# A change to a kernel

A Trainium2 kernel in raw Bass. Each change is traced through the code before it is run; then its result is given, and at the end why.

## The inputs

From the reference program:

~~~python
kernel_name = 'mk_recurrent_d1_jaxref_r8_0e30f8'
~~~

The reference program's inputs, by name, type and shape:

~~~text
L0_attn_x: float32 [4, 512, 256]
L0_attn_Wq: float32 [256, 128]
L0_attn_Wk: float32 [256, 128]
L0_attn_Wkg1: float32 [256, 16]
L0_attn_Wkg2: float32 [16, 128]
L0_attn_bkg2: float32 [128]
L0_attn_Wv: float32 [256, 256]
L0_attn_Wg: float32 [256, 256]
L0_attn_bg: float32 [256]
L0_attn_Wo: float32 [256, 256]
L0_attn_ln1_w: float32 [256]
L0_attn_ln2_w: float32 [256]
L0_attn_W1: float32 [256, 704]
L0_attn_W3: float32 [256, 704]
L0_attn_W2: float32 [704, 256]
L0_ffn_router_w: float32 [16, 256]
L0_ffn_expert_bias: float32 [16]
L0_ffn_gate_proj: float32 [16, 256, 224]
L0_ffn_up_proj: float32 [16, 256, 224]
L0_ffn_down_proj: float32 [16, 224, 256]
~~~

## The kernel

This version passes the check below. Parts that the changes do not touch are left out, as marked.

~~~python
from contextlib import ExitStack
import concourse.bass as bass
from concourse import mybir
F32 = mybir.dt.float32
F32R = mybir.dt.float32r
F16 = mybir.dt.float16
I32 = mybir.dt.int32
U32 = mybir.dt.uint32
ALU = mybir.AluOpType
ACT = mybir.ActivationFunctionType
AX = mybir.AxisListType
P = 128
EPS = 1e-5
SEED_OF_NEG_HALF = 0x5F3759DF - 0x400000 - 0x40000000
ROOT_STEPS = 8
def sem_chain(eng, sem, base, per=0, it=0, between=None):
    count = [base]
    def step(ins):
        if ins is None:
            return count[0]
        count[0] += 1
        ins.then_inc(sem, 1)
        if between:
            between()
        eng.wait_ge(sem, it * per + count[0])
        return count[0]
    return step
def build_block(nc, x, Wq, Wk, Wkg1, Wkg2, bkg2, Wv, Wg, bg, Wo, ln1_w, ln2_w, W1, W3, W2,
                router_w, expert_bias, gate_proj, up_proj, down_proj, out):
    B, L, D = x.shape
    T = B * L
    NT = T // P
    TPB = L // P
    KC = D // P
    E, _, I = gate_proj.shape
# ... lines 36 to 38 left out
    H = 16
    KD = QK // H
    HD = D // H
    DH = HD // KC
    KS = float(HD) ** -0.5
# ... lines 44 to 49 left out
    PAIR = 2
# ... lines 51 to 53 left out
    ROW = D + 2 + E
    SCALE_C, TOKEN_C, WEIGHT_C = D, D + 1, D + 2
    HK = I // 2
    IC = 2
    assert QK == P and D == 2 * P and B * H * KD * HD == 4 * P * HD and L == 512
    QC, KCOL, ZC, VC, GC = 0, QK, 2 * QK, 3 * QK, 3 * QK + D
    WA = 3 * QK + 2 * D
    FT = [(c * P, min(P, F - c * P)) for c in range((F + P - 1) // P)]
    NF = len(FT)
# ... lines 63 to 65 left out
    HP = [slice(0, P)] * (NF - 1) + [slice(REST, P)]
    xr = x.rearrange("b l d -> (b l) d").rearrange("(t p) d -> p t d", p=P)
    outr = out.rearrange("b l d -> (b l) d").rearrange("(t p) d -> p t d", p=P)
    v_dram = nc.dram_tensor("v_scratch", (B, HD, H, L), F32, kind="Internal").ap()
    rows_dram = nc.dram_tensor("rows_scratch", (SLOTS, ROW), F32, kind="Internal").ap()
    y_dram = [nc.dram_tensor(f"y_scratch{i}", (T + P, D), F32, kind="Internal").ap() for i in range(2)]
    with ExitStack() as ctx:
        def sem(name):
            return ctx.enter_context(nc.semaphore(name))
        def sb(name, shape, dt, scope=ctx):
            return scope.enter_context(nc.sbuf_tensor(name, shape, dt))
        xn = sb("xn", [P, NT, D], F32)
        zrow = sb("zrow", [P, PAIR, ROW], F32)
# ... lines 79 to 84 stand in the diff
        before16 = sb("before16", [P, P], F16)
        sumk = sb("sumk", [P, 2 * P - H], F32)
        head_i = sb("head_i", [P, H], I32)
        head_m = sb("head_m", [P, H], I32)
        restart = sb("restart", [P, NT, E], F32)
# ... lines 90 to 111 left out
        att = ExitStack()
        q_sb = sb("q_sb", [P, T], F32, att)
        k_sb = sb("k_sb", [P, T], F32, att)
        a_sb = sb("a_sb", [P, T], F32, att)
        vrep = sb("vrep", [P, 2, 2, L], F32, att)
        kv = sb("kv", [P, 2, 2, L], F32, att)
        st = sb("st", [P, 2, 2, L], F32, att)
        qs = sb("qs", [P, 2, 2, L], F32, att)
        sb("fill1", [P, KC * 2 * I], F32, att)
        g_sb = sb("g_sb", [P, KC, T], F32, att)
        wo = sb("wo", [P, KC, D], F32, att)
        w13 = sb("w13", [P, 2, KC, 2 * F], F16, att)
        w2 = sb("w2", [P, NF, D], F32, att)
        pre = ExitStack()
        w_a = sb("w_a", [P, 2, KC, WA], F16, pre)
        rw = sb("rw", [P, 2, KC, E], F16, pre)
# ... lines 128 to 132 left out
        rw_raw = sb("rw_raw", [E, D], F32, pre1)
        wv_mean = sb("wv_mean", [P, KC, H], F32, pre1)
# ... lines 135 to 144 left out
        M16 = rsb("M16", dt=F16)
# ... lines 146 to 151 left out
        base = rsb("base", (P, E))
# ... lines 153 to 157 left out
        an2T = sb("an2T", [P, 2, KC, L], F16, att)
        sg = sb("sg", [P, 2, L], F32, att)
        h_mlp = sb("h_mlp", [P, NF, L], F32, att)
        sb("fill_rt", [P, 256], F32, att)
        rows = sb("rows", [P, NT, ROW], F32, att)
        oT = sb("oT", [P, KC, L], F32, att)
        pre2 = ExitStack()
        anT = sb("anT", [P, 2, 2, KC, L], F16, pre2)
        vt = sb("vt", [P, 2, L], F32, pre2)
# ... lines 167 to 173 stand in the diff
        ghead = [sb(f"ghead{i}", [P, TPB * H], F32, att) for i in range(3)]
        grow = [sb(f"grow{i}", [P, TPB], F32, att) for i in range(4)]
        att.close()
        UN = 16
        w_gu_f = sb("w_gu", [P, E + 1, KC * 2 * I], F32)
        w_gu = w_gu_f[:, :, :].bitcast(F16).rearrange("p e (a c n) -> p e a c n", a=2, c=KC)
        gu_raw = w_gu_f[:, :, :].rearrange("p e (c n) -> p e c n", c=KC)
        X = sb("X", [P, UN, ROW], F32)
        sb("fill2", [P, KC * T + KC * D - UN * ROW], F32)
        xT = sb("xT", [P, 2, 2, KC, P], F16)
        y = sb("y", [P, UN, D], F32)
# ... lines 185 to 187 left out
        xback_f = sb("xback", [P, NT, D], F32)
        wd = sb("wd", [HK, E, IC, D], F32)
        sum_f = w_gu_f[:, :, :].rearrange("p e n -> p (e n)")
        turn_ps = ctx.enter_context(nc.psum_tensor("turn_ps", [P, 2, 512], F32))
        mm_ps = ctx.enter_context(nc.psum_tensor("mm_ps", [P, 4, 512], F32))
        sum_ps = ctx.enter_context(nc.psum_tensor("sum_ps", [P, 2, 512], F32))
        PS = T0, T1 = [turn_ps[:, i, :] for i in range(2)]
# ... lines 195 to 200 stand in the diff
            const_pool const_dve x_in0 x_in1 x_in2 x_in3 wqk_in wv_in wg_in wz_in ln1_in bz_in bg_in late_in stats ln_chain ln_ready
            an_ready anhi_ready anlo_ready xn_ready wk1_t wk1_copied wz_ready rw_t wprep_act wprep_dve w13_in
# ... lines 203 to 209 stand in the diff
            silu_ready tile_chain tiles_named fin_mul out_ready out_done""".split()}
        y_out = [s["y_out0"], s["y_out1"]]
        x_in = [sem(f"row_in{i}") for i in range(UN)]
        raw_in = [sem(f"raw_in{i}") for i in range(E // 2)]
        vr_in = [s["vr_in0"], s["vr_in1"]]
        vt_out = [s["vt_out0"], s["vt_out1"]]
        def rsqrt_of_neg_half(step, r, neg_half_v, t):
            step(nc.vector.tensor_scalar(r.bitcast(I32), neg_half_v.bitcast(I32), -0.5, float(SEED_OF_NEG_HALF), ALU.mult, ALU.add))
            step(nc.vector.tensor_tensor(t, r, r, ALU.mult))
            step(nc.vector.tensor_tensor(t, t, neg_half_v, ALU.mult))
            step(nc.vector.scalar_tensor_tensor(out=t, in0=t, scalar=5.0 / 3.0, in1=t, op0=ALU.add, op1=ALU.mult))
            step(nc.vector.scalar_tensor_tensor(out=r, in0=t, scalar=1.25, in1=r, op0=ALU.add, op1=ALU.mult))
            step(nc.vector.tensor_tensor(t, r, r, ALU.mult))
            step(nc.vector.scalar_tensor_tensor(out=t, in0=t, scalar=3.375, in1=neg_half_v, op0=ALU.mult, op1=ALU.mult))
            return nc.vector.scalar_tensor_tensor(out=r, in0=t, scalar=2.25, in1=r, op0=ALU.add, op1=ALU.mult)
        xq = [s[f"x_in{c}"] for c in range(B)]
        WK1p = M[0][0:R, 0:KC * P].rearrange("p (c n) -> p c n", c=KC)
        RWp = O0[:, 0:KC * E].rearrange("p (c n) -> p c n", c=KC)
# ... lines 228 to 234 left out
        def dh_view(c, part, col):
            return w_a[:, part, c, col:col + D].rearrange("p (d h) -> p d h", d=HD)
        def dh_raw(c, col):
            return wa_raw[:, c, col:col + D].rearrange("p (h d) -> p d h", d=HD)
# ... lines 239 to 250 left out
            return p + 1 if i == G0_OUT and p < B - 1 else None
        def triple(pe, out_ap, pairs):
            for n, (lhsT, rhs) in enumerate(pairs):
                last = nc.tensor.matmul(out_ap, lhsT, rhs, start=(n == 0), stop=(n == len(pairs) - 1))
# ... lines 255 to 262 stand in the diff
        pair_bc = lambda ap: ap.rearrange("p (a l) -> p a l", a=1).to_broadcast((P, 2, L))
        QUARTER = P // 4
        PER = QUARTER // H
        def value_dim(u, j):
            n = 2 * u + j
            return n // DH * DH + n % 4 * PER + n % DH // 4
        def wait(eng, sem_, value):
            if not isinstance(value, int) or value > 0:
                eng.wait_ge(sem_, value)
        MLP_FROM = U - 1
        def turns(eng, step_fn):
            batch = lambda i: i if 0 <= i < B else None
            for it in range(1, B + 2):
                for u in range(U if it <= B else MLP_FROM):
                    c, m = (it - 1, u - MLP_FROM) if u >= MLP_FROM else (it - 2, u + U - MLP_FROM)
                    step_fn(batch(it), batch(it - 1), batch(c), m, u, (it - B) * U + u)
        head4 = lambda ap: ap.rearrange("p (t h) -> p t h", t=TPB)
# ... lines 280 to 288 left out
        ysum = [sum_f[:, c * TPP * D:(c + 1) * TPP * D] for c in range(PIECES)]
        ysum2 = [sum_f[:, (PIECES + c) * TPP * D:(PIECES + c + 1) * TPP * D] for c in range(PIECES)]
# ... lines 291 to 295 left out
        assert experts_at(U + MLP_FROM - 1)[-1] == E - 1
        block = ctx.enter_context(nc.Block())
        @block.sync
        def _(sp):
            def load_x(c):
                sp.dma_start(xn[:, c * TPB:(c + 1) * TPB, :], xr[:, c * TPB:(c + 1) * TPB, :]).then_inc(xq[c], 16)
            load_x(0)
            sp.dma_start(wa_raw[:, :, VC:VC + D], Wv.rearrange("(c p) n -> p c n", p=P)).then_inc(s["wv_in"], 16)
            for w, col in ((Wq, QC), (Wk, KCOL)):
                sp.dma_start(wa_raw[:, :, col:col + QK], w.rearrange("(c p) n -> p c n", p=P)).then_inc(s["wqk_in"], 16)
            sp.dma_start(wa_raw[:, :, GC:GC + D], Wg.rearrange("(c p) n -> p c n", p=P)).then_inc(s["wg_in"], 16)
# ... lines 307 to 309 left out
            with nc.allow_non_contiguous_dma(reason="a few hundred numbers"):
                sp.dma_start(bz[:, :], strided(bkg2, 0, [[1, KD], [KD, H], [1, 1]])).then_inc(s["bz_in"], 16)
                for c in range(KC):
                    sp.dma_start(bgT[:, c:c + 1], strided(bg, c * DH, [[1, DH], [HD, H], [1, 1]])).then_inc(s["bg_in"], 16)
# ... lines 314 to 323 left out
            for c in range(KC):
                sp.dma_start(wo[:, c, :], bass.AP(tensor=Wo.tensor, offset=Wo.offset + c * DH * D,
                                                      ap=[[D, DH], [HD * D, H], [1, D]])).then_inc(s["wo_in"], 16)
# ... lines 327 to 335 left out
            def load_values(b, u):
                if u % 4 == 0:
                    sp.wait_ge(vt_out[u // 4], 16 * (b + 2))
                if b > 0 or u >= 2:
                    sp.wait_ge(s["kv_ready"], b * U + (u + 1))
                for j in range(2):
                    src = v_dram[bass.ds(b, 1), value_dim(u, j)].rearrange("b h l -> (b h) l")
                    sp.dma_start(vrep[:, u % 2, j, :], bass.AP(tensor=src.tensor, offset=src.offset,
                                                               ap=[[0, KD], [L, H], [1, L]])).then_inc(vr_in[u % 2], 16)
# ... lines 345 to 355 left out
            for u in range(U):
                load_values((u + 2) // U, (u + 2) % U)
# ... lines 358 to 360 left out
                fill_rows(1 if u < U - 2 else 2)
            for b in range(1, B):
                for u in range(2 if b == 1 else 0, U):
                    load_values(b, u)
                    fill_rows(2)
            sp.wait_ge(s["gla_used"], U * B + 2)
            sp.wait_ge(s["y_zero"], 16 * U)
            def load_gate_up(e):
                for i, w in enumerate((gate_proj, up_proj)):
# ... lines 370 to 375 stand in the diff
                             down_proj[e0:e1].rearrange("e (i p) d -> p (e i) d", p=HK)).then_inc(s["wd_in"], 16)
            def load_rows(g, u):
                sp.dma_start(X[:, u, :], rows_dram[bass.ds((g * UN + u) * P, P), :]).then_inc(x_in[u], 16)
            sp.wait_ge(s["tpn_ready"], KC * B)
# ... lines 380 to 383 left out
            sp.wait_ge(s["gu_ready"], 2 * NF * B)
# ... lines 385 to 410 left out
        def _(pool):
            step = sem_chain(pool, s["pool_chain"], 0)
            step(nc.gpsimd.memset(zrow[:, :, :], 0.0))
            nc.gpsimd.iota(zero_token.bitcast(I32), pattern=[[1, PAIR], [0, 1]], base=0,
                           channel_multiplier=PAIR).then_inc(s["zero_slot"], 1)
            step(nc.gpsimd.iota(rows[:, :, TOKEN_C:TOKEN_C + 1].bitcast(U32), pattern=[[P, NT], [0, 1]], base=0,
                                channel_multiplier=1))
            for m in (ident, ident16):
                step(nc.gpsimd.memset(m[:, :], 0.0))
                step(nc.gpsimd.affine_select(out=m[:, :], in_=m[:, :], compare_op=ALU.not_equal, fill=1.0, base=0,
                                             pattern=[[-1, P]], channel_multiplier=1))
            step(nc.gpsimd.memset(ones16[:, :], 1.0))
            step(nc.gpsimd.affine_select(out=before16[:, :], in_=ones16[:, :], compare_op=ALU.is_gt, fill=0.0, base=0,
                                         pattern=[[1, P]], channel_multiplier=-1))
            step(nc.gpsimd.iota(head_i[:, :], pattern=[[-1, H]], base=H, channel_multiplier=1))
            step(nc.gpsimd.memset(sumk[:, :], 0.0))
# ... lines 427 to 429 left out
            step(nc.gpsimd.iota(steps128[:, :, :], pattern=[[0, E], [P, NT]], base=0, channel_multiplier=0,
                                allow_small_or_imprecise_dtypes=True))
            nc.gpsimd.iota(tile_no[:, :], pattern=[[0, 1]], base=0, channel_multiplier=1,
                           allow_small_or_imprecise_dtypes=True).then_inc(s["const_pool"], 1)
            def normed_rows(t):
                nc.gpsimd.tensor_scalar(rows[:, t, 0:D], xn[:, t, :], rsq[:, 1, t:t + 1], shift[:, 1, t:t + 1], ALU.mult,
                                        ALU.add).then_inc(s["an_ready"], 1)
            def decay_sum(p):
                pool.wait_ge(s["z_ready"], p + 1)
                nc.gpsimd.tensor_tensor(zr[:, :], zr[:, :], ze[:, :], ALU.add).then_inc(s["zs_ready"], 1)
            pool.wait_ge(s["ln_ready"], 1)
            for t in range(TPB):
                normed_rows(t)
            pool.wait_ge(s["ln_ready"], 2)
# ... lines 444 to 449 stand in the diff
                pool.sem_inc(s["pool_turn"], 1)
                nc.gpsimd.tensor_tensor(qs[:, u % 2, :, :], st[:, u % 2, :, :], pair_bc(q_sb[:, TOK(a)]),
                                        ALU.mult).then_inc(s["qs_ready"], 1)
            def mlp_weights(c, part):
# ... lines 454 to 458 left out
                if part == 2:
                    step(nc.gpsimd.tensor_tensor(w13[:, 1, c, :], raw, w13[:, 0, c, :], ALU.subtract))
            pool.sem_inc(s["qs_ready"], 2)
            pool.wait_ge(s["evac_act"], ACT_NTH[Q_OUT])
            for u in range(U):
# ... lines 464 to 466 left out
                if u < 2:
                    for t in range((u + 2) * TPB, (u + 3) * TPB):
# ... lines 469 to 483 left out
                        rows[:, t, :], None).then_inc(s["scatter"], 16)
            def step_fn(a, b, c, m, u, n):
                if a is not None:
                    if u == 0:
# ... lines 488 to 495 stand in the diff
                    pool.wait_ge(s["zero_fill"], 16 * FILLS)
                if b == 0 and u >= SCATTER_FROM:
                    scatter(FIRST_SCATTERS[u - SCATTER_FROM])
                if b:
                    scatter(SCATTERS[u])
            turns(pool, step_fn)
            pool.wait_ge(s["pool_turn"], U * B)
            pool.wait_ge(s["scatter"], 16 * NT * TOP)
            pool.sem_inc(s["y_slots"], UN)
            pool.wait_ge(s["y_zero"], 16 * U)
            def add_out(g, u):
                pool.wait_ge(s["ye_ready"], g * UN + (u + 3))
                wait(pool, y_out[u % 2], g * (16 * UN // 2) + 16 * (u // 2))
                pool.sem_inc(s["y_slots"], 1)
                nc.gpsimd.indirect_dma_start(
                    y_dram[u % 2], bass.IndirectOffsetOnAxis(ap=X[:, u, TOKEN_C:TOKEN_C + 1].bitcast(U32), axis=0),
                    y[:, u, :], None, compute_op=ALU.add).then_inc(y_out[u % 2], 16)
# ... lines 513 to 520 left out
        def _(act):
            chain = sem_chain(act, s["act_chain"], 0)
# ... lines 523 to 530 left out
            for c in range(KC):
                nc.scalar.activation(qk_view(w_a[:, 0, c, QC:QC + 2 * QK]), qk_raw(c), ACT.Copy,
                                     scale=ln1[:, c:c + 1]).then_inc(s["wprep_act"], 1)
            act.wait_ge(s["wz_ready"], 1)
            for c in range(KC):
                nc.scalar.activation(hk_view(w_a[:, 0, c, ZC:ZC + QK], False), hk_view(Zp[:, c, :], True), ACT.Copy,
                                     scale=ln1[:, c:c + 1]).then_inc(s["wprep_act"], 1)
            act.wait_ge(s["wv_ready"], 1)
            for c in range(KC):
                nc.scalar.activation(dh_view(c, 0, VC), dh_raw(c, VC), ACT.Copy,
                                     scale=ln1[:, c:c + 1]).then_inc(s["wprep_act"], 1)
            def router_high():
                act.wait_ge(s["rw_t"], 1)
                nc.scalar.activation(rw[:, 0, :, :], RWp, ACT.Copy).then_inc(s["wprep_act"], 1)
            def gate_weights():
                act.wait_ge(s["wg_in"], 16)
                for c in range(KC):
                    nc.scalar.activation(dh_view(c, 0, GC), dh_raw(c, GC), ACT.Copy,
# ... lines 549 to 553 left out
            def high_rows(p):
                for c in range(KC):
# ... lines 556 to 558 left out
                    nc.scalar.activation(anT[:, p % 2, 0, c, :], PS[c], ACT.Copy).then_inc(s["anhi_ready"], 1)
            def decay(p):
                act.wait_ge(s["zs_ready"], p + 1)
                nc.scalar.activation(A_BANK if p == 0 else a_sb[:, TOK(p)], zr[:, :], ACT.Exp,
                                     scale=-1.0 / NORMALIZER).then_inc(s["a_bank"] if p == 0 else s["a_ready"], 1)
            def take_out(p, i):
# ... lines 565 to 569 left out
                if i in (V0_OUT, V1_OUT):
                    c = i - V0_OUT
                    act.wait_ge(vt_out[c], 16 * (p + 1))
                    nc.scalar.activation(vt[:, c, :], bank_of(p, i), ACT.Copy).then_inc(s["vt_ready"], 1)
# ... lines 574 to 580 left out
                if i == K_OUT and p == 0:
                    nc.scalar.activation(K_BANK, bank_of(p, i), ACT.Copy).then_inc(s["evac_act"], 1)
                if i == K_OUT and p > 0:
                    nc.scalar.activation(k_sb[:, TOK(p)], bank_of(p, i), ACT.Copy).then_inc(s["evac_act"], 1)
                if i == Q_OUT:
                    nc.scalar.activation(q_sb[:, TOK(p)], bank_of(p, i), ACT.Copy).then_inc(s["evac_act"], 1)
                if i in (G0_OUT, G1_OUT):
                    c = i - G0_OUT
                    nc.scalar.activation(g_sb[:, c, TOK(p)], bank_of(p, i), ACT.Identity,
                                         bias=bgT[:, c:c + 1]).then_inc(s["evac_act"], 1)
# ... lines 591 to 598 stand in the diff
            router_high()
            take_out(0, V0_OUT)
            gate_weights()
            act.wait_ge(s["bz_neg"], 1)
            act.wait_ge(s["bg_in"], 16 * KC)
# ... lines 604 to 607 left out
            for u in range(U):
# ... lines 609 to 620 left out
            def next_banks(a):
                act.wait_ge(s["kv_ready"], (a + 1) * U + 2)
                fill_bank(K_BANK, k_sb, a + 1, "k_bank")
                act.wait_ge(s["st_ready"], (a + 1) * 2 * U + 4)
                fill_bank(A_BANK, a_sb, a + 1, "a_bank")
# ... lines 626 to 632 left out
            def rows_high(g, u):
# ... lines 634 to 636 left out
                nc.scalar.activation(xT[:, u % 2, 0, :, :].rearrange("p c n -> p (c n)"), PS[u % 2][:, 0:KC * P],
                                     ACT.Copy).then_inc(s["xh_ready"], 1)
            def gate_silu(c, m):
                act.wait_ge(s["gu_ready"], c * 2 * NF + (2 * m + 1))
                act.wait_ge(s["hf_ready"], c * NF + (m + 1))
                nc.scalar.activation(sg[HP[m], m % 2, :], M[2 * m % NBANK][0:FT[m][1], :], ACT.Silu).then_inc(s["sg_ready"], 1)
            def step_fn(a, b, c, m, u, n):
# ... lines 644 to 659 stand in the diff
                        nc.scalar.activation(gs[:, :, :], g_sb[:, :, TOK(b)], ACT.Silu).then_inc(s["gs_ready"], 1)
                    if u == 5:
                        for t in range(TPB):
                            if t % 2 == 0:
                                act.wait_ge(s["xb_ready"], b * 2 + (t // 2 + 1))
                                act.sem_inc(s["act_turn"], 1)
                            nc.scalar.activation(on[:, t, :], xn[:, TILES(b, t, 1), :].rearrange("p a d -> p (a d)"), ACT.Square,
                                                 accum_out=grow[3][:, t:t + 1]).then_inc(s["ms_ready"], 1)
                    if u == 6:
                        act.wait_ge(s["row_rstd"], b + 1)
                        wait(act, s["tpn_ready"], b * KC)
                        act.sem_inc(s["act_turn"], 1)
                        for t in range(TPB):
                            nc.scalar.activation(an2[:, t, :], xn[:, TILES(b, t, 1), :].rearrange("p a d -> p (a d)"), ACT.Copy,
                                                 scale=grow[1][:, t:t + 1]).then_inc(s["an2_ready"], 1)
                if a is not None and u == U - 1 and a + 1 < B:
                    next_banks(a)
                if b is not None and u == 6:
                    for i in range(KC):
                        act.wait_ge(s["tpn_ready"], b * KC + (i + 1))
# ... lines 680 to 685 stand in the diff
                    rows_high(0, 0)
                    rows_high(0, 1)
                for e in experts_at(n):
                    act.wait_ge(raw_in[e // 2], 64)
                    wait(act, s["ew_ready"], e)
                    nc.scalar.activation(w_gu[:, e, 0, :, :], gu_raw[:, e + 1, :, :], ACT.Copy).then_inc(s["ewh_ready"], 1)
            turns(act, step_fn)
            act.wait_ge(s["act_turn"], 4 * B)
# ... lines 694 to 696 left out
            def tile_silu(g, u):
# ... lines 698 to 700 left out
                nc.scalar.activation(sl[:, u % 2, :], M[u % 2][:, 0:I], ACT.Silu, scale=X[:, u, SCALE_C:SCALE_C + 1])\
                    .then_inc(s["sl_ready"], 1)
            def tile_rest(g, u):
# ... lines 704 to 706 left out
                nc.scalar.activation(hT[:, u % 2, :, :], M[2 + u % 2][0:HK, 0:IC * P].rearrange("p (i n) -> p i n", i=IC),
                                     ACT.Copy).then_inc(s["he_ready"], 1)
            def tile_out(g, u):
# ... lines 710 to 714 left out
                nc.scalar.activation(y[:, u, :], sum_ps[:, u % 2, 0:D], ACT.Copy, scale=X[:, u, bass.ds(e + WEIGHT_C, 1)])\
                    .then_inc(s["ye_ready"], 1)
            def tiles(g, first, last):
                for u in range(LAST_U + 1 if last else UN):
# ... lines 719 to 725 left out
                    elif not first:
# ... lines 727 to 740 left out
        def _(dve):
# ... lines 742 to 773 left out
            nc.vector.tensor_reduce(wv_mean[:, :, :], wv, AX.X, ALU.add).then_inc(s["wv_mean"], 1)
            dve.wait_ge(s["wv_mean"], 1)
            nc.vector.tensor_scalar(wv_mean[:, :, :], wv_mean[:, :, :], -1.0 / HD, None, ALU.mult).then_inc(s["wv_mean"], 1)
            dve.wait_ge(s["wv_mean"], 2)
            nc.vector.tensor_tensor(wv, wv, wv_mean[:, :, :].rearrange("p c (h a) -> p c h a", a=1)
                                    .to_broadcast((P, KC, H, HD)), ALU.add).then_inc(s["wv_ready"], 1)
            dve.wait_ge(s["ln1_in"], 16)
            def qk_low(w):
                for c in range(KC):
                    dve.wait_ge(s["wprep_act"], c + 1)
                    nc.vector.scalar_tensor_tensor(out=qk_view(w_a[:, 1, c, QC:QC + 2 * QK])[:, w], in0=qk_raw(c)[:, w],
                                                   scalar=ln1[:, c:c + 1], in1=qk_view(w_a[:, 0, c, QC:QC + 2 * QK])[:, w],
                                                   op0=ALU.mult, op1=ALU.subtract).then_inc(s["wprep_dve"], 1)
            def dh_low(col, before):
                for c in range(KC):
                    dve.wait_ge(s["wprep_act"], before + c + 1)
                    nc.vector.scalar_tensor_tensor(out=dh_view(c, 1, col), in0=dh_raw(c, col), scalar=ln1[:, c:c + 1],
                                                   in1=dh_view(c, 0, col),
                                                   op0=ALU.mult, op1=ALU.subtract).then_inc(s["wprep_dve"], 1)
            def decay_low():
                dve.wait_ge(s["wprep_act"], 2 * KC)
                for c in range(KC):
                    nc.vector.scalar_tensor_tensor(out=hk_view(w_a[:, 1, c, ZC:ZC + QK], False), in0=hk_view(Zp[:, c, :], True),
                                                   scalar=ln1[:, c:c + 1], in1=hk_view(w_a[:, 0, c, ZC:ZC + QK], False),
                                                   op0=ALU.mult, op1=ALU.subtract).then_inc(s["wprep_dve"], 1)
            def router_low():
                dve.wait_ge(s["wprep_act"], 3 * KC + 1)
                nc.vector.tensor_tensor(rw[:, 1, :, :], RWp, rw[:, 0, :, :], ALU.subtract).then_inc(s["wprep_dve"], 1)
            def low_rows(p):
                for c in range(KC):
                    dve.wait_ge(s["anhi_ready"], p * KC + (c + 1))
                    nc.vector.tensor_tensor(anT[:, p % 2, 1, c, :], PS[c], anT[:, p % 2, 0, c, :],
                                            ALU.subtract).then_inc(s["anlo_ready"], 1)
# ... lines 807 to 832 left out
            nc.vector.tensor_scalar(sumk[:, P - H:P], head_m[:, :], 0.0, KS, ALU.is_equal, ALU.mult).then_inc(s["const_dve"], 1)
# ... lines 834 to 837 left out
            dve.sem_inc(s["kv_ready"], 2)
            dve.sem_inc(s["st_ready"], 4)
            def recurrence(a, u):
                r = u % 2
                dve.wait_ge(vr_in[r], a * 16 * U + 32 * (u // 2 + 1))
                dve.wait_ge(s["st_ready"], a * 2 * U + (2 * u + 2))
                if u == 0 and a == 0:
                    dve.wait_ge(s["evac_act"], ACT_NTH[K_OUT])
                if u == 0 and a > 0:
                    dve.wait_ge(s["k_bank"], a)
                nc.vector.tensor_tensor(kv[:, r, :, :], vrep[:, r, :, :], pair_bc(K_BANK),
                                        ALU.mult).then_inc(s["kv_ready"], 1)
                yield
                dve.wait_ge(s["kv_ready"], a * U + (u + 3))
                dve.wait_ge(s["qs_ready"], a * U + (u + 1))
                if u == 0:
                    dve.wait_ge(s["a_bank"], a + 1)
                for j in range(2):
                    nc.vector.tensor_tensor_scan(st[:, r, j, :], A_BANK, kv[:, r, j, :], 0.0,
                                                 ALU.mult, ALU.add).then_inc(s["st_ready"], 1)
# ... lines 858 to 897 left out
            nc.vector.tensor_tensor(prod[:, :, :], lg[:, :, :], m8[:, :, 0:1].to_broadcast((P, NT, E)),
                                    ALU.subtract).then_inc(s["ex_in"], 1)
# ... lines 900 to 928 left out
            step(nc.vector.tensor_tensor(slot[:, :, :], CUM, inc[:, :, :].rearrange("p e t -> p t e"), ALU.add))
            step(nc.vector.tensor_tensor(slot[:, :, :], slot[:, :, :],
                                         base[:, :].rearrange("p (a e) -> p a e", a=1).to_broadcast((P, NT, E)), ALU.add))
# ... lines 932 to 935 left out
            nc.vector.tensor_scalar(slot_u[:, :, :], s8[:, :, 0:TOP], -1.0, None, ALU.add).then_inc(s["route_ready"], 1)
            def own_tiles():
                step = sem_chain(dve, s["tile_chain"], 0)
                step(nc.vector.tensor_tensor(owner[:, :], ntc[:, :], tile_no[:, :].to_broadcast((P, E)), ALU.is_le))
                step(nc.vector.tensor_reduce(own[:, :], owner[:, :], AX.X, ALU.add))
# ... lines 941 to 951 left out
            def split_low(n):
                for e in experts_at(n):
                    dve.wait_ge(s["ewh_ready"], e + 1)
                    nc.vector.tensor_tensor(w_gu[:, e, 1, :, :], gu_raw[:, e + 1, :, :], w_gu[:, e, 0, :, :],
                                            ALU.subtract).then_inc(s["ew_ready"], 1)
            dve.sem_inc(s["xe_ready"], 2)
            def rows_out(g, u):
                dve.wait_ge(s["xh_ready"], g * UN + (u + 3))
                nc.vector.tensor_tensor(xT[:, u % 2, 1, :, :].rearrange("p c n -> p (c n)"), PS[u % 2][:, 0:KC * P],
                                        xT[:, u % 2, 0, :, :].rearrange("p c n -> p (c n)"), ALU.subtract).then_inc(s["xe_ready"], 1)
            def gated(c, m):
                up = M[(2 * m + 1) % NBANK] if m < NF - 1 else M[2 * m % NBANK]
                dve.wait_ge(s["sg_ready"], c * NF + (m + 1))
                dve.wait_ge(s["gu_ready"], c * 2 * NF + (2 * m + 2))
                if m == 0:
                    dve.wait_ge(s["w2_ready"], c * 2 + 2)
                nc.vector.tensor_tensor(h_mlp[HP[m], m, :], up[HP[m], :], sg[HP[m], m % 2, :],
                                        ALU.mult).then_inc(s["hf_ready"], 1)
            AHEAD = {0: (0, 1), 1: (2,), 2: (3,), 3: ()}
            def add_mlp(c):
                for i in range(2):
                    dve.wait_ge(s["w2_ready"], c * 2 + (i + 3))
                    xt = xn[:, TILES(c, 2 * i, 2), :].rearrange("p t d -> p (t d)")
                    nc.vector.tensor_tensor(xt, M[(2 * NF - 1 + i) % NBANK], xt, ALU.add).then_inc(s["xc_ready"], 1)
            def step_fn(a, b, c, m, u, n):
                if a == 1 and u < BESIDE:
                    pass
                elif a is not None:
# ... lines 980 to 985 stand in the diff
                    own_tiles()
                if b == B - 1 and u == 2:
                    name_tiles()
# ... lines 989 to 1001 stand in the diff
                                ghead[1][:, 2 * i * H:(2 * i + 2) * H].rearrange("p (t a h) -> p t a h", t=2, a=1)
                                .to_broadcast((P, 2, HD, H)), ALU.mult).then_inc(s["on_ready"], 1)
                    if u == 5:
                        for i in range(2):
                            dve.wait_ge(s["wo_ready"], b * 2 + (i + 1))
                            xt = xn[:, TILES(b, 2 * i, 2), :].rearrange("p t d -> p (t d)")
                            nc.vector.tensor_tensor(xt, PS[i], xt, ALU.add).then_inc(s["xb_ready"], 1)
                    if u == 5:
                        chain = sem_chain(dve, s["row_dve"], 0, ROOT_STEPS, b)
                        dve.wait_ge(s["ms_ready"], b * 4 + 4)
# ... lines 1012 to 1024 stand in the diff
                    for i in range(2):
                        dve.wait_ge(s["tpb_ready"], b * 2 + (i + 1))
                        nc.vector.tensor_tensor(gs[:, i, :], PS[i], gs[:, i, :], ALU.mult).then_inc(s["og_ready"], 1)
                if c == B - 1 and m == U - 1:
# ... lines 1029 to 1035 left out
            def hidden(g, u):
                dve.wait_ge(s["sl_ready"], g * UN + (u + 1))
                dve.wait_ge(s["ht_ready"], g * UN + (u + 1))
                nc.vector.scalar_tensor_tensor(out=h[:, u % 2, :], in0=M[u % 2][:, I:2 * I], scalar=X[:, u, SCALE_C:SCALE_C + 1],
# ... lines 1040 to 1051 left out
            for c in range(PIECES):
# ... lines 1053 to 1056 left out
                nc.vector.tensor_tensor(ysum[c], ysum[c], xback[c], ALU.add).then_inc(s["out_ready"], 1)
        @block.tensor
        def _(pe):
            pe.wait_ge(s["const_pool"], 1)
            pe.wait_ge(s["wz_in"], 48)
            for c in range(KC):
                last = nc.tensor.transpose(WK1p[:, c, :], wk1[:, c, :], ident[:, :])
            last.then_inc(s["wk1_t"], 1)
            for c in range(KC):
                last = nc.tensor.transpose(RWp[:, c, :], rw_raw[:, c * P:(c + 1) * P], ident[0:E, 0:E])
# ... lines 1067 to 1071 left out
            pe.sem_inc(s["gla_used"], 2)
            pe.sem_inc(s["w2_ready"], 2)
            def turn_rows(p):
                wait(pe, s["anlo_ready"], p * KC)
                for t in range(TPB):
                    pe.wait_ge(s["an_ready"], p * TPB + (t + 1))
# ... lines 1078 to 1104 left out
            def read_out(a, u):
                pe.wait_ge(s["qs_ready"], a * U + (u + 3))
                if u % 4 == 0:
                    pe.wait_ge(s["oT_evac"], a * 2 + (u // 4 + 2))
# ... lines 1109 to 1113 left out
                last.then_inc(s["gla_used"], 1)
# ... lines 1115 to 1119 left out
            for u in range(U):
# ... lines 1121 to 1126 left out
            read_out(0, U - 1)
            def transpose_rows(g, u):
                pe.wait_ge(x_in[u], 16 * (g + 1))
                pe.wait_ge(s["xe_ready"], g * UN + (u + 1))
                for n in range(KC):
                    last = nc.tensor.transpose(PS[u % 2][:, n * P:(n + 1) * P], X[:, u, n * P:(n + 1) * P], ident[:, :])
                last.then_inc(s["xt_ready"], 1)
            def w2_products(c, u):
                if c == B - 1 and u == NF:
                    pe.wait_ge(s["an2lo_ready"], KC * B)
                    transpose_rows(0, 0)
                    transpose_rows(0, 1)
                pe.wait_ge(s["hf_ready"], c * NF + (NF + 2))
                for t in (2 * (u - NF), 2 * (u - NF) + 1):
                    last = triple(pe, M[(2 * NF - 1 + u - NF) % NBANK][:, (t % 2) * D:(t % 2 + 1) * D],
                                  [(h_mlp[HP[m], m, t * P:(t + 1) * P], w2[HP[m], m, :]) for m in range(NF)])
                last.then_inc(s["w2_ready"], 1)
            def gate_up_mlp(c, m):
                if m == 0:
                    pe.wait_ge(s["an2lo_ready"], c * KC + KC)
                    pe.wait_ge(s["xc_ready"], c * 2 + 2)
                    if c == 0:
                        pe.wait_ge(s["route_ready"], 1)
                        pe.wait_ge(s["prep_done"], 1)
                last = m == NF - 1
                for i in range(1 if last else 2):
                    if i == 0:
                        pe.wait_ge(s["hf_ready"], c * NF + (m + 1))
                    else:
                        wait(pe, s["sg_ready"], c * NF + m)
                    col = 2 * FULL if last else i * FULL + m * P
                    triple(pe, M[(2 * m + i) % NBANK],
                           [(w13[:, wl, kc, col:col + P], an2T[:, hl, kc, :])
                            for kc in range(KC) for hl, wl in ((0, 0), (0, 1), (1, 0))])\
                        .then_inc(s["gu_ready"], 2 if last else 1)
            def step_fn(a, b, c, m, u, n):
                if a == 1 and u == 2:
                    pe.wait_ge(s["m16_ready"], 1)
                    pe.wait_ge(s["evac_act"], len(ACT_NTH) * B)
                    sel = M16[:, :, :].rearrange("p t e -> p (t e)")
                    nc.tensor.matmul(M[0][:, 0:NT * E], before16[:, :], sel, start=True, stop=True)
# ... lines 1168 to 1178 stand in the diff
                                pe.wait_ge(s["oT_evac"], b * 2 + (kc + 3))
                                last = nc.tensor.transpose(PS[i][:, n * P:(n + 1) * P], oT[:, kc, t * P:(t + 1) * P], ident[:, :])
                            last.then_inc(s["tpo_ready"], 1)
                    if b == B - 1 and u == 1:
                        pe.wait_ge(s["own_ready"], 1)
                        nc.tensor.transpose(M[3][0:1, 0:P], own[:, 0:1], ident[:, :]).then_inc(s["own_turned"], 1)
                    if u == 3:
                        pe.wait_ge(s["on_ready"], b * 2 + 2)
                        for i in range(2):
                            for t in range(TPB):
                                last = nc.tensor.transpose(PS[i][:, t * P:(t + 1) * P], on[:, t, i * P:(i + 1) * P], ident[:, :])
                            last.then_inc(s["tpb_ready"], 1)
                    if u == 4:
# ... lines 1192 to 1194 left out
                            pe.wait_ge(s["w2_in"], 32)
                        for t in range(TPB):
                            last = triple(pe, PS[t // 2][:, (t % 2) * D:(t % 2 + 1) * D],
                                          [(gs[:, kc, t * P:(t + 1) * P], wo[:, kc, :]) for kc in range(KC)])
# ... lines 1199 to 1210 stand in the diff
                    read_out(a, u)
            turns(pe, step_fn)
            pe.wait_ge(s["tiles_named"], 1)
            e_first = expert(pe, 0)
            attention_over(pe)
            pe.sem_inc(s["eg_ready"], 2)
            pe.sem_inc(s["ht_ready"], 2)
            pe.sem_inc(s["dn_ready"], 2)
            def gate_up(g, u, e):
# ... lines 1220 to 1222 left out
                triple(pe, M[u % 2][:, 0:2 * I],
                       [(xT[:, u % 2, hl, kc, :], w_gu[:, bass.ds(e, 1), wl, kc, :].rearrange("p a n -> p (a n)"))
                        for kc in range(KC) for hl, wl in ((0, 0), (0, 1), (1, 0))]).then_inc(s["eg_ready"], 1)
            def transpose_hidden(g, u):
                pe.wait_ge(s["hm_ready"], g * UN + (u + 3))
                pe.wait_ge(s["he_ready"], g * UN + (u + 1))
                for i in range(IC):
                    last = nc.tensor.transpose(M[2 + u % 2][0:HK, i * P:(i + 1) * P], h[:, u % 2, i * HK:(i + 1) * HK], ident[:, :])
                last.then_inc(s["ht_ready"], 1)
            def down(g, u, e):
                pe.wait_ge(s["he_ready"], g * UN + (u + 3))
                pe.wait_ge(s["ye_ready"], g * UN + (u + 1))
                triple(pe, sum_ps[:, u % 2, 0:D],
                       [(hT[:, u % 2, i, :], wd[:, bass.ds(e, 1), i, :].rearrange("p a n -> p (a n)")) for i in range(IC)])\
                    .then_inc(s["dn_ready"], 1)
            def tiles(g, first, last):
                for u in range(LAST_U + 1 if last else UN):
# ... lines 1240 to 1248 left out
                    elif not first:
# ... lines 1250 to 1261 left out
            def add_piece(i, c):
                pe.wait_ge(x_in[PIECES * i + c], 16 * GROUPS + 16)
                ins = nc.tensor.matmul(SUM_BANKS[c], ident[:, :], (ysum, ysum2)[i][c], start=(i == 1), stop=(i == 0))
# ... lines 1265 to 1293 left out
~~~

## The check

Each version is built for the chip and then run in the instruction-level simulator with its race detector on. The run must end, and the outputs must be finite and agree with the reference within bounds. A version can fail by a data race, a semaphore race, a deadlock, NaN or inf, wrong values, a read of memory that it has not written, or a refusal by the build. The simulator fills memory that was never written with NaN and refuses most reads of bytes that still belong to an earlier tile.

## Change 1, to the kernel above

~~~diff
--- before.py
+++ after.py
@@ -79,6 +79,7 @@
         zero_token = zrow[:, :, TOKEN_C:TOKEN_C + 1]
         ident = sb("ident", [P, P], F32)
         ident16 = sb("ident16", [P, P], F16)
+        neg16 = sb("neg16", [P, P], F16)
         slot_u = sb("slot_u", [P, NT, TOP], U32)
         tile_expert = sb("tile_expert", [1, SLOT_TILES], U32)
         ones16 = sb("ones16", [P, P], F16)
@@ -167,7 +168,7 @@
         zr = sb("zr", [P, L], F32, pre2)
         ze = sb("ze", [P, L], F32, pre2)
         pre2.close()
-        sq = sb("sq", [P, TPB, D], F32, att)
+        sq = sb("sq", [P, KC, L], F32, att)
         gs = sb("gs", [P, KC, L], F32, att)
         on = sb("on", [P, TPB, D], F32, att)
         an2 = sb("an2", [P, TPB, D], F32, att)
@@ -195,6 +196,7 @@
         M = [mm_ps[:, i, :] for i in range(4)]
         O0, O1 = [sum_ps[:, i, :] for i in range(2)]
         K_BANK, A_BANK = M[3], O1
+        HEAD_SUMS = T0[:, 0:TPB * H]
         SUM_BANKS = [T0, T1] + M + [O0, O1]
         NBANK = 3
         s = {n: sem(n) for n in """
@@ -203,7 +205,7 @@
             wo_in w2_in zero_fill tp_ready proj_ready evac_act evac_dve z_ready zs_ready
             a_ready dve_chain pool_chain act_chain exp_ready m16_ready cum_ready route_ready own_ready own_turned ex_in
             scatter zero_slot zero_row bz_neg wv_mean wv_ready dve_max vt_ready vt_out0 vt_out1 prep_done vr_in0 vr_in1
-            k_bank a_bank kv_ready st_ready qs_ready gla_used oT_evac pool_turn act_turn tpo_ready sq_ready
+            neg_const neg_ready head_sums k_bank a_bank kv_ready st_ready qs_ready gla_used oT_evac pool_turn act_turn tpo_ready sq_ready
             head_dve on_ready tpb_ready gs_ready og_ready wo_ready xb_ready ms_ready
             row_dve row_rstd an2_ready tpn_ready an2hi_ready an2lo_ready gu_ready sg_ready hf_ready w2_ready xc_ready y_zero ew_ready ewh_ready wd_in xt_ready xh_ready xe_ready eg_ready sl_ready
             hm_ready ht_ready he_ready dn_ready ye_ready y_out0 y_out1 y_slots act_turn3 xr_in ysum_ready
@@ -255,8 +257,8 @@
             return last
         U = HD // 2
         SCATTER_FROM = 5
-        HEAD_STEPS = 2 + ROOT_STEPS
-        SCATTERS = (1, 4, 3, 3, 4, 3, 3, 3)
+        HEAD_STEPS = 1 + ROOT_STEPS
+        SCATTERS = (1, 4, 3, 3, 3, 4, 3, 3)
         FIRST_SCATTERS = (2, 1, 3)
         TOK = lambda b: bass.ds(b * L, L)
         TILES = lambda b, i=0, n=TPB: bass.ds(b * TPB + i, n)
@@ -370,6 +372,8 @@
                     sp.dma_start(gu_raw[:, e + 1, :, i * I:(i + 1) * I],
                                  w[e].rearrange("(c p) n -> p c n", p=P)).then_inc(raw_in[e // 2], 16)
             for e in range(E):
+                if e % 2 == 0 and e >= 4:
+                    sp.wait_ge(raw_in[e // 2 - 2], 64)
                 load_gate_up(e)
             def load_down(e0, e1):
                 sp.dma_start(wd[:, e0:e1, :, :].rearrange("p e i d -> p (e i) d"),
@@ -444,6 +448,9 @@
             for t in range(TPB, 2 * TPB):
                 normed_rows(t)
             decay_sum(0)
+            step(nc.gpsimd.memset(neg16[:, :], 0.0))
+            nc.gpsimd.affine_select(out=neg16[:, :], in_=neg16[:, :], compare_op=ALU.not_equal, fill=-1.0, base=0,
+                                    pattern=[[-1, P]], channel_multiplier=1).then_inc(s["neg_const"], 1)
             def product(a, u):
                 pool.wait_ge(s["st_ready"], a * 2 * U + (2 * u + 6))
                 pool.wait_ge(s["gla_used"], a * U + (u + 1))
@@ -488,8 +495,6 @@
                         pool.wait_ge(s["evac_act"], len(ACT_NTH) * a + ACT_NTH[Q_OUT])
                     if b and u == 2:
                         pool.wait_ge(s["head_dve"], (b + 1) * HEAD_STEPS)
-                    if u == 5:
-                        pool.wait_ge(s["row_rstd"], b + 1)
                     product(a, u)
                 if b == 0 and u == SCATTER_FROM:
                     pool.wait_ge(s["route_ready"], 1)
@@ -591,8 +596,13 @@
             def fill_bank(bank, src, a, ready):
                 nc.scalar.activation(bank, src[:, TOK(a)], ACT.Copy).then_inc(s[ready], 1)
             def value_half(a, half):
+                if half:
+                    act.wait_ge(s["oT_evac"], a * 2 + 3)
+                    nc.scalar.activation(sq[:, 0, :], oT[:, 0, :], ACT.Square).then_inc(s["sq_ready"], 1)
                 act.wait_ge(s["gla_used"], a * U + (2 + (8 if half else 4)))
                 wait(act, s["tpo_ready"], a * 2)
+                if half:
+                    nc.scalar.activation(sq[:, 1, :], O0, ACT.Square).then_inc(s["sq_ready"], 1)
                 nc.scalar.activation(oT[:, half, :], O0, ACT.Copy).then_inc(s["oT_evac"], 1)
             act.sem_inc(s["oT_evac"], 2)
             high_rows(0)
@@ -644,16 +654,9 @@
                 if b == 0:
                     half, k = u % (U // 2), -(-(NT + 1) // (U // 2))
                     zero(y_dram[u // (U // 2)][half * k * P:min((half + 1) * k, NT + 1) * P], "y_zero")
-                if c is not None and m < NF:
+                if c is not None and 0 < m < NF:
                     gate_silu(c, m)
                 if b is not None:
-                    if u == 0:
-                        wait(act, s["on_ready"], b * 2)
-                        for i in range(2):
-                            act.wait_ge(s["tpo_ready"], b * 2 + (i + 1))
-                            nc.scalar.activation(
-                                sq[:, 2 * i:2 * i + 2, :].rearrange("p t (h d) -> p t d h", d=HD),
-                                PS[i].rearrange("p (t d h) -> p t d h", t=2, d=HD), ACT.Square).then_inc(s["sq_ready"], 1)
                     if u == 1:
                         wait(act, s["wo_ready"], b * 2)
                         act.sem_inc(s["act_turn"], 1)
@@ -680,6 +683,11 @@
                         if i == 0:
                             wait(act, s["gu_ready"], b * 2 * NF)
                         nc.scalar.activation(an2T[:, 0, i, :], PS[i], ACT.Copy).then_inc(s["an2hi_ready"], 1)
+                    for i in range(KC):
+                        act.wait_ge(s["neg_ready"], b * KC + (i + 1))
+                        nc.scalar.activation(an2T[:, 1, i, :], PS[i], ACT.Copy).then_inc(s["an2lo_ready"], 1)
+                if c is not None and m == 0:
+                    gate_silu(c, m)
                 if a is not None and u in (4, 7):
                     value_half(a, int(u == 7))
                 if c == B - 1 and m == U - 1:
@@ -980,6 +988,10 @@
                     for ahead in AHEAD.get(u, (u,)):
                         for _ in recurrence(a, ahead):
                             pass
+                        if ahead == 0 and c is not None:
+                            gated(c, 0)
+                elif c is not None and m == 1:
+                    gated(c, 0)
                 if c and m == 0:
                     add_mlp(c - 1)
                 if b == B - 1 and u == 0:
@@ -989,13 +1001,12 @@
                 if b is not None:
                     if u == 1:
                         chain = sem_chain(dve, s["head_dve"], 0, HEAD_STEPS, b)
-                        dve.wait_ge(s["sq_ready"], b * 2 + 2)
-                        chain(nc.vector.tensor_reduce(ghead[0][:, :], sq[:, :, :].rearrange("p t (h d) -> p (t h) d", d=HD),
-                                                      AX.X, ALU.add))
-                        chain(nc.vector.tensor_scalar(ghead[0][:, :], ghead[0][:, :], -0.5 / HD, -0.5 * EPS, ALU.mult, ALU.add))
+                        dve.wait_ge(s["head_sums"], b + 1)
+                        chain(nc.vector.tensor_scalar(ghead[0][:, :], HEAD_SUMS, -0.5 / HD / KS, -0.5 * EPS, ALU.mult, ALU.add))
                         chain(rsqrt_of_neg_half(chain, ghead[1][:, :], ghead[0][:, :], ghead[2][:, :]))
                     if u == 2:
                         for i in range(2):
+                            dve.wait_ge(s["tpo_ready"], b * 2 + (i + 1))
                             nc.vector.tensor_tensor(
                                 on[:, 2 * i:2 * i + 2, :].rearrange("p t (d h) -> p t d h", d=HD),
                                 PS[i].rearrange("p (t d h) -> p t d h", t=2, d=HD),
@@ -1012,13 +1023,8 @@
                         chain(nc.vector.tensor_scalar(grow[0][:, :], grow[3][:, :], -0.5 / D, -0.5 * EPS, ALU.mult, ALU.add))
                         rsqrt_of_neg_half(chain, grow[1][:, :], grow[0][:, :], grow[2][:, :])\
                             .then_inc(s["row_rstd"], 1)
-                    if u == 6:
-                        for i in range(KC):
-                            dve.wait_ge(s["an2hi_ready"], b * KC + (i + 1))
-                            nc.vector.tensor_tensor(an2T[:, 1, i, :], PS[i], an2T[:, 0, i, :],
-                                                    ALU.subtract).then_inc(s["an2lo_ready"], 1)
                 split_low(n - 1)
-                if c is not None and m < NF:
+                if c is not None and 0 < m < NF:
                     gated(c, m)
                 if b is not None and u == 3:
                     dve.wait_ge(s["gs_ready"], b + 1)
@@ -1168,11 +1174,26 @@
                     nc.tensor.matmul(M[0][:, NT * E:2 * NT * E], ones16[:, :], sel, start=True, stop=True).then_inc(s["cum_ready"], 1)
                 if c is not None and m < NF:
                     gate_up_mlp(c, m)
+                if b is not None and u == 6:
+                    for t in range(TPB):
+                        pe.wait_ge(s["an2_ready"], b * 4 + (t + 1))
+                        for i in range(KC):
+                            last = nc.tensor.transpose(PS[i][:, t * P:(t + 1) * P], an2[:, t, i * P:(i + 1) * P], ident[:, :])
+                            if t == TPB - 1:
+                                last.then_inc(s["tpn_ready"], 1)
                 if a is not None and u > 0:
                     read_out(a, u - 1)
                 if b is not None:
                     if u == 0:
                         wait(pe, s["an2lo_ready"], b * KC)
+                        pe.wait_ge(s["sq_ready"], b * 2 + 2)
+                        for t in range(TPB):
+                            for kc in range(KC):
+                                last = nc.tensor.matmul(HEAD_SUMS[:, t * H:(t + 1) * H], sq[:, kc, t * P:(t + 1) * P],
+                                                        sumk[:, P - H:P], start=(kc == 0), stop=(kc == KC - 1))
+                        last.then_inc(s["head_sums"], 1)
+                    if u == 1:
+                        pe.wait_ge(s["head_dve"], b * HEAD_STEPS + 1)
                         for i in range(2):
                             for n in range(4):
                                 t, kc = 2 * i + n // 2, n % 2
@@ -1199,12 +1220,11 @@
                             if t % 2:
                                 last.then_inc(s["wo_ready"], 1)
                     if u == 6:
-                        for t in range(TPB):
-                            pe.wait_ge(s["an2_ready"], b * 4 + (t + 1))
-                            for i in range(KC):
-                                last = nc.tensor.transpose(PS[i][:, t * P:(t + 1) * P], an2[:, t, i * P:(i + 1) * P], ident[:, :])
-                                if t == TPB - 1:
-                                    last.then_inc(s["tpn_ready"], 1)
+                        pe.wait_ge(s["neg_const"], 1)
+                        for i in range(KC):
+                            pe.wait_ge(s["an2hi_ready"], b * KC + (i + 1))
+                            nc.tensor.matmul(PS[i], neg16[:, :], an2T[:, 0, i, :], start=False, stop=True)\
+                                .then_inc(s["neg_ready"], 1)
                 if c is not None and m >= NF:
                     w2_products(c, m)
                 if a is not None and u == U - 1:
~~~

### Trace

1. Hunks in diff order.
 - `neg16` is added: 128 fp16, 256 bytes a partition.
 - `sq` goes from `[P, TPB, D]` to `[P, KC, L]`: 1024 fp32 either way.
 - `HEAD_SUMS = T0[:, 0:TPB * H]`: 64 columns of a turn bank.
 - Semaphores `neg_const`, `neg_ready` and `head_sums` are added.
 - `HEAD_STEPS` becomes 9; `SCATTERS` is reordered.
 - SP paces the expert loads by `raw_in`; Pool builds `neg16` and drops its `row_rstd` wait.
 - ACT squares in `value_half`, drops the u=0 squares, writes the low half of `an2T`, and runs `gate_silu(c, 0)` later.
 - DVE runs `gated(c, 0)` one step later, scales `HEAD_SUMS`, waits `tpo_ready`, and loses the `an2T` subtraction.
 - PE moves the `an2` transposes earlier, sums heads by matmul, moves the oT transposes to u=1, and adds `neg16` matmuls.

2. Constants. H=16 and D=256 give HD=16, KC=2, U=8, MLP_FROM=7; L=512 gives TPB=4, and `x_in0..3` gives B=4. So m=0 falls at u=7 and m=1 at the next u=0. `SCATTERS` sums to 24 before and after.

3. Expert pacing. e=4 waits `raw_in[0]` for 64. Experts 0 and 1 each issue two DMAs of 16, which is 64. The loads awaited were issued earlier, so no cycle forms.

4. `neg16`. `step(memset)` waits for its completion, then `affine_select` fills -1 on the diagonal and raises `neg_const`. PE has `pe.wait_ge(s["neg_const"], 1)` before the read. The operand is written and ordered.

5. Head sums. Are the scale and the partition mapping right? `sumk[:, P-H:P]` is the mask times KS, and the DVE divides by KS. Both `wo` and the view `"p (t d h)"` use partition d*16+h, so the mask selects p mod 16. T0 columns t*16..t*16+15 receive the two kc terms in one group each, and the next group's start harms only finished groups. The values hold.

6. `HEAD_STEPS`. The chain is one `tensor_scalar`, seven root steps and the returned one: 9. PE's `head_dve >= b*9+1` is the completion of the `HEAD_SUMS` read, so the u=1 transposes may overwrite T0. DVE then waits `tpo_ready` b*2+1 and b*2+2 before reading PS. This closes.

7. `value_half(a, 1)`. `oT_evac >= a*2+3` is the initial 2, two per earlier batch, and half 0's increment; it covers the read of `oT[:, 0, :]`. O0 is squared after `gla_used >= a*8+10`, and its copy follows on ACT, a FIFO queue, before `oT_evac` rises. Can the square overwrite `sq` before PE has read it? PE raises `head_sums` at u=0, DVE builds `head_dve` from it and later `row_rstd`, which ACT awaits at u=6 before writing at u=7. Ordered in the steady loop. For a=0, `sq` lies where `anT` of `pre2` stood (the first 4096 bytes, index 0, last used by p=2), and the order against those reads is in left-out lines.

8. Deferred gate. `gated(c, 0)` at u=0 runs after `recurrence(a, 0)`. At it=2, c=0, m=1 it takes the first branch. At it=4 and it=5, a is None and `elif c is not None and m == 1` runs it. At it=1 c is None for u<7, so `pass` skips nothing. Does PE wait on it too soon? `gate_up_mlp(c, 1)` asks `hf_ready >= c*NF+2`, and `w2_products` asks c*NF+NF+2, so the offset is 2 and product 0 is first needed at m=2. The second half of m=1 reuses bank 0 and waits `sg_ready >= c*NF+1`, supplied by ACT at u=7. No cycle.

9. u=6 handshakes. PE transposes after `an2_ready`; ACT copies the high half after `tpn_ready`; PE subtracts after `an2hi_ready`; ACT copies the low half after `neg_ready`. Each waits on something issued earlier on its partner. The next PS write at u=0 waits `an2lo_ready`. The order is closed; the arithmetic remains.

10. The subtraction is `nc.tensor.matmul(PS[i], neg16[:, :], an2T[:, 0, i, :], start=False, stop=True)` over 512 columns, one whole bank. Do all 512 written bits stand when it starts? For bank i the writes before it are four fp32 transposes, t=0..3, into columns 0-127, 128-255, 256-383 and 384-511.

11. Does a later transpose clear the earlier columns' bits? The Trainium skill's PSUM page says a matmul with `first_mm` clears the bits of the whole 2 KiB bank in the quadrants it writes, and then sets only its own columns. It also says a matmul without it adds where the bit is set. The printed transposes pass no flag. The PS banks are reused by transposes for every batch and must replace the old contents. The page reserves "never accumulates" for 1- and 2-byte transposes, while an fp32 transpose does set bits. These fp32 transposes must replace rather than add, so likely each starts its own group. After t=3, then, only columns 384-511 have the bit set.

12. Following that through: columns 0-383 are overwritten with -hi, and columns 384-511 become x-hi. ACT copies -hi into `an2T[:, 1]` for tokens 0-383 of each batch. `gate_up_mlp` forms hi*W_hi + hi*W_lo + lo*W_hi; with lo=-hi the first and third cancel, leaving hi*W_lo, nearly zero. The MLP's hidden activations collapse for three quarters of the tokens. All values are finite. The old DVE subtraction needed no bits, so it was unaffected.

13. Does anything set the bits for columns 0-383 between t=3 and the subtraction? At u=6 PE issues only `read_out(a, 5)`, whose destination is O0, then the `neg16` matmuls. Nothing printed restores them.

14. Weighing. Semaphores and orders examined close, except the a=0 overlay whose lines are unseen. The expected failure is wrong values from the accumulating matmul over a bank filled by four separately started transposes, certain on every schedule if the transpose starts a group. The flag itself is inferred from the reuse of PS, which leaves some doubt; were the earlier bits kept, the version should pass.

Verdict before the run: it gives wrong values (chance of passing: 35 in 100).

### Result

The version deadlocked.

~~~text
DeadlockException: Deadlock detected!
simulate(): machine quiescent with 17 timeline(s) still parked — deadlock:
  core 0 I-1435: parked on SemWait { wait: SyncWait { sync_type: semaphore, id: 169, ant_name: Some("gla_used"), wait_mode: sem_ge_imm, wait_value: Some(14), wait_reg: None }, receive_overhead_ns: 4 }
  core 0 I-155: parked on SemWait { wait: SyncWait { sync_type: semaphore, id: 166, ant_name: Some("kv_ready"), wait_mode: sem_ge_imm, wait_value: Some(15), wait_reg: None }, receive_overhead_ns: 0 }
  core 0 I-3479: parked on SemWait { wait: SyncWait { sync_type: semaphore, id: 143, ant_name: Some("cum_ready"), wait_mode: sem_ge_imm, wait_value: Some(1), wait_reg: None }, receive_overhead_ns: 7 }
[cut]
~~~

## Trying a fix

The printed waits belong to batch 1; the list is cut after three. `kv_ready` 15 is SP's `load_values(1, 6)`: 8 + 7. `gla_used` 14 is ACT's `value_half(1, 0)`: 8 + 6. `cum_ready` 1 is likely the routing code of DVE, left out, which runs before its `turns`. PE raises `cum_ready` at a=1, u=2. The change made PE wait at b=0, u=1 for `head_dve >= 1`, which DVE raises only in its own turns, after routing. So PE waits for DVE and DVE for PE. `read_out(1, 0)` leaves `gla_used` at 2 + 8 + 1 = 11, and four batch-1 products leave `kv_ready` at 14. The counts must be issued before PE's new wait. Moving their block to u=1, where it opens the step, keeps the shared use of T0 intact; the printed steps show no other such wait.

~~~diff
--- before.py
+++ after.py
@@ -1167,5 +1167,5 @@
                         .then_inc(s["gu_ready"], 2 if last else 1)
             def step_fn(a, b, c, m, u, n):
-                if a == 1 and u == 2:
+                if a == 1 and u == 1:
                     pe.wait_ge(s["m16_ready"], 1)
                     pe.wait_ge(s["evac_act"], len(ACT_NTH) * B)
~~~

PE now raises `cum_ready` before it waits on `head_dve`, so DVE can leave routing. Routing's recurrences reach `recurrence(1, 3)`, which needs `product(1, 1)` and `gla_used` 10, already given by `read_out(0, 7)`; the earlier block should therefore close no new cycle. The larger risk is the accumulation of `neg16` over four transposes, doubted in steps 11 and 12, which the deadlock may have hidden as wrong values. Chance of passing: 42 in 100.

The patched version stopped with an error in the simulator.

~~~text
RuntimeError: I-4724: start=False matmul into turn_ps outside an open accumulation group in that PSUM bank (none started, already stopped, or the data belongs to another group): missing start=True?
~~~

### A second try, on top of the first

The deadlock is gone; a second fault, which it hid, now shows. I-4724 is a `start=False` matmul into `turn_ps`. The only printed one into a turn bank without an open group is the `neg16` product, the matmul that steps 10 to 12 doubted: the four transposes before it leave no group open. The subtraction needs a group of its own. For each 128 columns, start it with `neg16` times the high half and add `an2` times `ident`, which is the transposed row; the sum is the same x-hi, and no open group is read midway. PE thus reads `an2` after `tpn_ready`. ACT rewrites it only after `neg_ready`, but SP waits on `tpn_ready` `KC * B`, likely to load over that space, so that wait must move to `neg_ready`.

~~~diff
--- before.py
+++ after.py
@@ -381,5 +381,5 @@
             def load_rows(g, u):
                 sp.dma_start(X[:, u, :], rows_dram[bass.ds((g * UN + u) * P, P), :]).then_inc(x_in[u], 16)
-            sp.wait_ge(s["tpn_ready"], KC * B)
+            sp.wait_ge(s["neg_ready"], KC * B)
             sp.wait_ge(s["scatter"], 16 * NT * TOP)
             for u in range(UN):
@@ -1224,6 +1224,9 @@
                         for i in range(KC):
                             pe.wait_ge(s["an2hi_ready"], b * KC + (i + 1))
-                            nc.tensor.matmul(PS[i], neg16[:, :], an2T[:, 0, i, :], start=False, stop=True)\
-                                .then_inc(s["neg_ready"], 1)
+                            for t in range(TPB):
+                                last = triple(pe, PS[i][:, t * P:(t + 1) * P],
+                                              [(neg16[:, :], an2T[:, 0, i, t * P:(t + 1) * P]),
+                                               (an2[:, t, i * P:(i + 1) * P], ident[:, :])])
+                            last.then_inc(s["neg_ready"], 1)
                 if c is not None and m >= NF:
                     w2_products(c, m)
~~~

Each group now starts, adds and stops over the same 128 columns, as `triple` already does for `wo`. `neg_ready` still rises KC times a batch, on the last product of bank i, so ACT's counts hold. SP's wait comes later in the same step, and nothing printed between the two counts needs SP. The remaining risk lies in left-out lines: another reuse of `an2`, or the order of `sq` over `anT` for batch 0. Chance of passing: 72 in 100.

The patched version passed the check.

In the simulator, not on a chip, the runs confirm both cures: `cum_ready` is raised before PE waits on `head_dve`, and the subtraction has groups of its own. It still runs on PE, but the patch gives up the single product onto the transposed rows, since PE forms those rows a second time. Moving SP's wait to `neg_ready` rests on a guess at left-out loads and was not tested alone. The counts could also stand just before the `head_dve` wait, which was not run.

## Why change 1 failed

The deciding rule comes from the code: each queue blocks on its own wait, so work that stands behind the wait cannot release it. The Trainium skill's page on hangs names an unsatisfiable set of waits as a cause, so a chip would hang too (not run).

Before the change, PE transposed `oT` at u=0, and the one wait printed there on a semaphore that DVE raises, `wait(pe, s["an2lo_ready"], b * KC)`, is skipped at b=0. PE thus reached the counts at u=2 without needing DVE's turn loop.

The second fault has its own rule, which the simulator enforces in the second run: as the message puts it, a `start=False` matmul like this one is refused outside an open accumulation group in its PSUM bank. The Trainium skill's PSUM page likewise has the first matmul of a group set `first_mm`, but the chip refuses nothing there: such a matmul adds where the written bit is set and overwrites where it is clear, and a stop changes no bit. The old subtraction ran on DVE, which only read the bank, so no group had to stay open after the transposes.

The trace in hindsight. Step 6 went wrong. It said that PE's `head_dve >= b*9+1` is the completion of the `HEAD_SUMS` read and ended "This closes." It checked what the wait protects, but not whether DVE could reach the increment while PE stood there.

The printed code pointed to it, though DVE's wait on `cum_ready` itself stands in left-out lines; that moving the counts ended the deadlock bears it out. The `slot` addition with `CUM` stands at the level of `def own_tiles`, ahead of DVE's `step_fn`, and PE raises `cum_ready` at u == 2. Step 14's statement that the orders examined close falls with it. So does its statement that the version should pass if the earlier bits were kept: the deadlock did not depend on the bits.

Steps 10 to 13 doubted the right matmul, and the second run stopped there once the deadlock was gone. It stopped by refusal, not by wrong values: the simulator found no open group, which is not a test of the written bits that those steps argued from. The result of step 12 was never computed, and the flag of the transposes is still not printed. The patched version no longer depends on that flag for the subtraction.

To carry over. When a change makes one queue wait for a semaphore that another queue raises, check what the other must finish before that increment, and whether any of it waits on work that the first queue issues after the new wait. When a matmul adds with `start=False`, find the matmul that opened its group. Check that no stop has closed the group, which the simulator refuses, and that no later start in the bank has cleared the written bits of its columns, which is what decides on the chip.
